# A change to a kernel

A Trainium2 kernel in Tile for eight cores. Each change is traced through the code before it is run; then its result is given, and at the end why.

## The inputs

From the reference program:

~~~python
kernel_name = 'mk_adaln_ffn_d1_seqx_r4_b1276e'
~~~

The reference program's inputs, by name, type and shape, before any split over the cores:

~~~text
x: bfloat16 [4, 512, 512]
fside_BxSxS_0: bfloat16 [4, 512, 512]
cond_512: bfloat16 [4, 128]
L0_cond_w: bfloat16 [512]
L0_cond_u: bfloat16 [512]
L0_ffn_gate_w: bfloat16 [32, 512]
L0_ffn_bias_corr: bfloat16 [32]
L0_ffn_up_w: bfloat16 [32, 256, 512]
L0_ffn_down_w: bfloat16 [32, 512, 256]
L0_ffn_shared_up_w: bfloat16 [1024, 512]
L0_ffn_shared_down_w: bfloat16 [512, 1024]
~~~

## The kernel

This version passes the check below.

~~~python
import numpy as np
from concourse import mybir
import concourse.bass as bass
from concourse.libnrt import ArmIdentity, get_dma_mask_from_physical
A = mybir.AluOpType
AF = mybir.ActivationFunctionType
BF = mybir.dt.bfloat16
F16 = mybir.dt.float16
F32 = mybir.dt.float32
I32 = mybir.dt.int32
ALL = [list(range(8))]
CORES = ("core_a", "core_b", "hbm")
LN_FLOOR = float(np.log(1e-8))
NT = 2048
DUMP = NT + 1
def input_shard_spec():
    return {
        "x": (("core_a", "core_b"), "hbm", None),
        "fside_BxSxS_0": (("core_a", "core_b"), None, None),
        "cond_512": (("core_a", "core_b"), None),
        "L0_ffn_up_w": (CORES, None, None),
        "L0_ffn_down_w": (CORES, None, None),
    }
def _consts():
    p = np.arange(128)
    ident = np.eye(128)
    notlater = -(p[:, None] >= p[None, :]).astype(np.float64)
    cb = np.concatenate([ident, notlater, np.ones((128, 128))], 1)
    hi = np.arange(32).repeat(4)[None].repeat(128, 0)
    lo = np.arange(8).repeat(4)[None].repeat(128, 0)
    tok = (np.arange(16)[None, :, None] * 128 + p[:, None, None] + 1).repeat(4, 2).reshape(128, 64)
    sel = np.zeros((128, 4, 128))
    for g in range(4):
        sel[p, g, g * 32 + p // 4] = 1
    blk = np.zeros((128, 16, 4))
    blk[p, :, p % 4] = 1
    ch = np.concatenate([hi, lo, sel.reshape(128, 512), blk.reshape(128, 64), tok], 1)
    tiny = -(np.arange(32) + 1) * 1e-30
    reset = np.ones((4, 16))
    reset[:, 0] = 0
    dump = DUMP + p[:, None] + 128 * (np.arange(8) // 4)[None, :]
    cf = np.concatenate([tiny[None].repeat(128, 0), reset.reshape(1, 64).repeat(128, 0), dump], 1)
    half = np.zeros((2, 128, 258))
    half[0, :, :256] = np.arange(256)
    half[1, :, :256] = 255 - np.arange(256)
    half[1, :, 256] = 1
    half[0, :, 257] = 1
    return cb, ch, cf, half
def kernel(tc, ins, outs):
    nc = tc.nc
    out = outs[0]
    pa_of = {arm.logical: arm.pa for arm in (ArmIdentity(k, n=128) for k in range(128))}
    ins = {k: v[tuple(slice(None) for _ in v.shape)] for k, v in ins.items()}
    cb_np, ch_np, cf_np, half_np = _consts()
    cb_d = nc.inline_tensor(cb_np.astype(mybir.dt.np(BF)), name="cb")
    ch_d = nc.inline_tensor(ch_np.astype(np.float16), name="ch")
    cf_d = nc.inline_tensor(cf_np.astype(np.float32), name="cf")
    half_d = nc.inline_tensor(half_np.astype(mybir.dt.np(BF)), name="halfc")
    x, fs, cond = ins["x"], ins["fside_BxSxS_0"], ins["cond_512"]
    w_i, u_i = ins["L0_cond_w"], ins["L0_cond_u"]
    gate, bias = ins["L0_ffn_gate_w"], ins["L0_ffn_bias_corr"]
    up_w, dn_w = ins["L0_ffn_up_w"], ins["L0_ffn_down_w"]
    sup, sdn = ins["L0_ffn_shared_up_w"], ins["L0_ffn_shared_down_w"]
    PE, ACT, DVE, POOL = (
        mybir.EngineType.PE, mybir.EngineType.Activation, mybir.EngineType.DVE, mybir.EngineType.Pool,
    )
    with (
        tc.sbuf_pool(name="sb", bufs=1) as sb,
        tc.psum_pool(name="ps", bufs=1) as ps,
        tc.tile_pool(name="dr", bufs=1, space=bass.MemoryType.DRAM) as dr,
        tc.manual_schedule(engines={PE, ACT, DVE, POOL, mybir.EngineType.SP}),
    ):
        nc.scalar.preload_act_table_set("natural_log_exp_and_others")
        pid = nc.sync.partition_id()
        hsel = nc.sync.snap(pid % 2)
        fo = sb.tile([128, 2, 512], BF, name="fo")
        fm = sb.tile([128, 2, 512], BF, name="fm")
        xs = sb.tile([128, 2, 512], BF, name="xs")
        hc = sb.tile([128, 258], BF, name="hc")
        flag = sb.tile([128, 2], F32, name="flag")
        cb = sb.tile([128, 384], BF, name="cb_s")
        ch = sb.tile([128, 736], F16, name="ch_s")
        val = sb.tile([128, 2, 64], F16, name="val")
        cf = sb.tile([128, 104], F32, name="cf_s")
        cond_b = sb.tile([128, 128], BF, name="cond_b")
        wu = sb.tile([8, 128], BF, name="wu")
        gw = sb.tile([32, 512], BF, name="gw")
        bias_b = sb.tile([128, 32], BF, name="bias_b")
        nc.scalar.dma_start(out=cond_b[:], in_=cond.to_broadcast([128, 128]))
        nc.scalar.dma_start(out=wu[0:4, :], in_=w_i.rearrange("(c p) -> c p", p=128))
        nc.scalar.dma_start(out=cb[:], in_=cb_d[:, :])
        nc.sync.dma_start(
            out=fo[:], in_=fs[0, bass.ds((1 - hsel) * 256, 256), :].rearrange("(a p) d -> p a d", p=128)
        )
        nc.sync.dma_start(out=hc[:], in_=half_d[bass.ds(hsel, 1), :, :].rearrange("o p f -> (o p) f"))
        nc.sync.dma_start(
            out=fm[:], in_=fs[0, bass.ds(hsel * 256, 256), :].rearrange("(a p) d -> p a d", p=128)
        )
        nc.sync.dma_start(out=xs[:], in_=x[0].rearrange("(a p) d -> p a d", p=128))
        nc.gpsimd.dma_start(out=wu[4:8, :], in_=u_i.rearrange("(c p) -> c p", p=128))
        nc.sync.dma_start(out=gw[:], in_=gate[:, :])
        nc.sync.dma_start(out=bias_b[:], in_=bias.unsqueeze(0).to_broadcast([128, 32]))
        ident, nlater, ones_b = cb[:, 0:128], cb[:, 128:256], cb[:, 256:384]
        sup_n = sb.tile([128, 8, 512], BF, name="sup_n")
        sdn_n = sb.tile([128, 4, 1024], BF, name="sdn_n")
        up_n = [sb.tile([128, 2, 512], BF, name=f"up_n{e}") for e in range(4)]
        dn_n = [sb.tile([128, 4, 256], BF, name=f"dn_n{e}") for e in range(4)]
        nc.sync.dma_start(out=sup_n[:], in_=sup[:, :].rearrange("(a p) d -> p a d", p=128))
        for e in range(4):
            nc.sync.dma_start(out=up_n[e][:], in_=up_w[e].rearrange("(a p) d -> p a d", p=128))
            nc.sync.dma_start(out=dn_n[e][:], in_=dn_w[e].rearrange("(a p) d -> p a d", p=128))
        nc.sync.dma_start(out=cf[:], in_=cf_d[:, :])
        nc.sync.dma_start(out=ch[:], in_=ch_d[:, 0:736])
        nc.sync.dma_start(out=val[:, 0, :], in_=ch_d[:, 736:800])
        yd = dr.tile([NT + 1 + 256, 512], BF, name="yd")
        part = dr.tile([NT + 1 + 512, 512], BF, name="part")
        zer = sb.tile([128, 2, 512], BF, name="zer")
        ones16 = sb.tile([128, 128], F16, name="ones16")
        one256 = sb.tile([128, 256], BF, name="one256")
        wrm = sb.tile([128, 256], BF, name="wrm")
        nc.vector.memset(wrm[:], 0.0)
        w_ps = ps.tile([128, 256], F32, name="w_ps", tag="tr", bufs=2)
        for q in range(12):
            nc.tensor.matmul(w_ps[:], lhsT=wrm[:, 0:128], rhs=wrm[:], start=True, stop=True)
        nc.gpsimd.memset(zer[:], 0.0)
        nc.gpsimd.memset(ones16[:], 1.0)
        nc.gpsimd.memset(one256[:], 1.0)
        nc.sync.dma_start(out=yd[DUMP : DUMP + 256, :].rearrange("(a p) d -> p a d", p=128), in_=zer[:])
        def clear(q):
            r0 = 1 + 256 * q
            nc.sync.dma_start(out=part[r0 : r0 + 256, :].rearrange("(a p) d -> p a d", p=128), in_=zer[:])
        nc.sync.dma_start(out=sdn_n[:], in_=sdn[:, :].rearrange("(a p) d -> p a d", p=128))
        for q in range(7):
            clear(q)
        s0 = sb.tile([128, 4], F32, name="s0")
        tfv = sb.tile([128, 1], F32, name="tfv")
        mixv = sb.tile([128, 2], F32, name="mixv")
        lmix = sb.tile([128, 2], F32, name="lmix")
        ewc = sb.tile([128, 4], F32, name="ewc")
        ucol = sb.tile([128, 4], F32, name="ucol")
        c30 = sb.tile([128, 1], F32, name="c30")
        nc.vector.memset(c30[:], 30.0)
        lndc = sb.tile([128, 4], F32, name="lndc")
        dcol = sb.tile([128, 4], F32, name="dcol")
        nc.vector.reduce_sum(out=s0[:, 0:1], in_=cond_b[:], axis=mybir.AxisListType.X)
        nc.vector.tensor_scalar(out=s0[:, 1:2], in0=s0[:, 0:1], scalar1=-1.0, scalar2=80.0, op0=A.mult, op1=A.min)
        nc.scalar.activation(s0[:, 2:3], s0[:, 1:2], AF.Exp)
        wu_ps = ps.tile([128, 8], BF, name="wu_ps", tag="sm")
        nc.tensor.transpose(wu_ps[:], wu[:], ident[0:8, 0:8])
        nc.scalar.activation(ewc[:], wu_ps[:, 0:4], AF.Exp)
        for q in range(4):
            nc.tensor.matmul(w_ps[:], lhsT=wrm[:, 0:128], rhs=wrm[:], start=True, stop=True)
        nc.vector.tensor_scalar(out=s0[:, 3:4], in0=s0[:, 2:3], scalar1=1.0, scalar2=None, op0=A.add)
        nc.vector.reciprocal(tfv[:], s0[:, 3:4])
        nc.vector.tensor_scalar(out=mixv[:, 0:1], in0=tfv[:], scalar1=0.5, scalar2=0.5, op0=A.mult, op1=A.add)
        nc.vector.tensor_scalar(out=mixv[:, 1:2], in0=tfv[:], scalar1=0.2, scalar2=0.8, op0=A.mult, op1=A.add)
        nc.scalar.activation(lmix[:], mixv[:], AF.Ln)
        nc.vector.tensor_scalar(out=ucol[:], in0=wu_ps[:, 4:8], scalar1=-1.0, scalar2=30.0, op0=A.mult, op1=A.add)
        nc.vector.tensor_scalar(out=lndc[:], in0=ewc[:], scalar1=-1.0, scalar2=lmix[:, 0:1], op0=A.mult, op1=A.add)
        nc.vector.tensor_scalar(out=lndc[:], in0=lndc[:], scalar1=-1e4, scalar2=None, op0=A.max)
        nc.scalar.activation(dcol[:], lndc[:], AF.Exp)
        jl = sb.tile([128, 4, 256], F32, name="jl")
        def d_jl(c, eng):
            eng.tensor_scalar(out=jl[:, c, :], in0=hc[:, 0:256], scalar1=lndc[:, c : c + 1], scalar2=None, op0=A.mult)
        nc.vector.tensor_copy(out=flag[:], in_=hc[:, 256:258])
        d_jl(0, nc.vector)
        fill = [w_ps]
        def keep_warm(n):
            for q in range(n):
                nc.tensor.matmul(fill[0][:], lhsT=wrm[:, 0:128], rhs=wrm[:], start=True, stop=True)
        idf = sb.tile([128, 128], F32, name="idf")
        ko_ps = ps.tile([128, 4, 256], BF, name="ko_ps", tag="tr", bufs=2)
        km_ps = ps.tile([128, 4, 256], BF, name="km_ps", tag="st", bufs=3)
        k_ps = ps.tile([128, 4, 256], BF, name="k_ps", tag="st", bufs=3)
        x_ps = ps.tile([128, 4, 256], BF, name="x_ps", tag="st", bufs=3)
        kmn = sb.tile([128, 2, 512], BF, name="kmn")
        xcl = sb.tile([128, 2, 512], BF, name="xcl")
        def flip(dst, src):
            for c in range(4):
                for a in range(2):
                    nc.tensor.transpose(
                        dst[:, c, a * 128 : a * 128 + 128], src[:, a, c * 128 : c * 128 + 128], ident
                    )
        flip(ko_ps, fo)
        arg = sb.tile([128, 4, 256], F32, name="arg")
        pw = sb.tile([128, 4, 256], F32, name="pw")
        car = sb.tile([128, 4, 2], F32, name="car")
        carF = sb.tile([128, 4, 2], F32, name="carF")
        fb = sb.tile([128, 2, 4, 2, 256], F32, name="fb", tag="b16b")
        fw, bw = fb[:, 0], fb[:, 1]
        so = sb.tile([128, 2, 4, 2, 256], F32, name="so", tag="b16c")
        src, own = so[:, 0], so[:, 1]
        work = sb.tile([128, 2, 4, 256], F32, name="work")
        lsg, eu = work[:, 0], work[:, 1]
        zz = sb.tile([128, 4, 256], F32, name="zz")
        y32 = sb.tile([128, 4, 256], F32, name="y32")
        y16 = sb.tile([128, 4, 256], BF, name="y16")
        kc = sb.tile([128, 4, 256], BF, name="kc")
        gT = sb.tile([128, 4, 32], F32, name="gT")
        def d_arg(c):
            nc.vector.scalar_tensor_tensor(arg[:, c, :], ko_ps[:, c, :], 30.0, jl[:, c, :], A.min, A.add)
        def a_pw(c):
            nc.scalar.activation(pw[:, c, :], arg[:, c, :], AF.Exp, accum_out=car[:, c, 1:2])
        def d_car_sum(c):
            nc.vector.scalar_tensor_tensor(
                arg[:, c, :], pw[:, c, :], 1.0, ko_ps[:, c, :], A.mult, A.mult, accum_out=car[:, c, 0:1]
            )
        def d_car(c0, n=2, summed=False):
            if not summed:
                for c in range(c0, c0 + n):
                    d_car_sum(c)
            cs = slice(c0, c0 + n)
            nc.vector.tensor_scalar(out=carF[:, cs], in0=car[:, cs], scalar1=flag[:, 0:1], scalar2=None, op0=A.mult)
            nc.vector.scalar_tensor_tensor(
                bw[:, cs, :, 255], car[:, cs], flag[:, 1:2], dcol[:, cs].unsqueeze(2).to_broadcast([128, n, 2]),
                A.mult, A.mult,
            )
        def a_src(c0, n=2):
            cs = slice(c0, c0 + n)
            nc.scalar.activation(src[:, cs, 1, :], km_ps[:, cs, :], AF.Exp)
        def a_kc(c0):
            nc.scalar.copy(kc[:, c0 : c0 + 2, :], k_ps[:, c0 : c0 + 2, :])
        def a_eu(c):
            nc.scalar.activation(eu[:, c, :], k_ps[:, c, :], AF.Relu, scale=-1.0, bias=ucol[:, c : c + 1])
            nc.scalar.activation(eu[:, c, :], eu[:, c, :], AF.Exp, scale=-1.0, bias=c30[:])
        def a_lsg(c0):
            cs = slice(c0, c0 + 2)
            nc.scalar.activation(lsg[:, cs], x_ps[:, cs], AF.Exp, scale=-1.0)
            nc.scalar.activation(lsg[:, cs], lsg[:, cs], AF.Ln, bias=1.0)
        def p_src(c):
            nc.gpsimd.tensor_tensor(out=src[:, c, 0, :], in0=src[:, c, 1, :], in1=kc[:, c, :], op=A.mult)
        def p_own(c):
            nc.gpsimd.tensor_tensor(out=own[:, c, 0, :], in0=eu[:, c, :], in1=kc[:, c, :], op=A.mult)
        def p_add(c, n):
            other = eu[:, c, :] if n else own[:, c, 0, :]
            nc.gpsimd.tensor_tensor(out=own[:, c, n, :], in0=other, in1=fw[:, c, n, :], op=A.add)
        def scan_f(c, n):
            nc.vector.tensor_tensor_scan(
                fw[:, c, n, :], dcol[:, c : c + 1].to_broadcast([128, 256]), src[:, c, n, :], carF[:, c, n : n + 1],
                A.mult, A.add,
            )
        def scan_b(c, n):
            nc.vector.tensor_tensor_scan(
                bw[:, c, n, 254::-1], src[:, c, n, 255:0:-1], dcol[:, c : c + 1].to_broadcast([128, 255]),
                bw[:, c, n, 255:256], A.add, A.mult,
            )
        sums = {}
        def add_up(c, n):
            t = ps.tile([128, 256], F32, name=f"sum{n}", tag=f"acc{n}")
            sums[c, n] = t
            terms = (own, bw)
            for q, term in enumerate(terms):
                nc.tensor.matmul(t[:], lhsT=idf[:], rhs=term[:, c, n, :], start=(q == 0), stop=(q == len(terms) - 1))
        lg_ps = ps.tile([128, 2, 32], F32, name="lg_ps", tag="sm")
        yst = {}
        def d_zz(c):
            nc.vector.scalar_tensor_tensor(zz[:, c, :], arg[:, c, :], LN_FLOOR, lsg[:, c, :], A.max, A.add)
            nc.scalar.activation(zz[:, c, :], zz[:, c, :], AF.Exp, scale=-1.0, bias=lmix[:, 1:2])
        def d_y(c, total=None):
            total = sums[c, 0][:] if total is None else total
            nc.vector.tensor_tensor(out=y32[:, c, :], in0=total, in1=zz[:, c, :], op=A.mult)
            for a in range(2):
                nc.tensor.matmul(
                    lg_ps[:, a, :], lhsT=y32[:, c, a * 128 : a * 128 + 128], rhs=gT[:, c, :],
                    start=(c == 0 and a == 0), stop=(c == 3 and a == 1), skip_group_check=True,
                )
            nc.scalar.copy(y16[:, c, :], y32[:, c, :])
        def y_flip(c):
            if c == 0:
                yst[0] = ps.tile([128, 2, 512], BF, name="y_ps", tag="st", bufs=3)
            for a in range(2):
                nc.tensor.transpose(
                    yst[0][:, a, c * 128 : c * 128 + 128], y16[:, c, a * 128 : a * 128 + 128], ident
                )
        supT = sb.tile([128, 4, 1024], BF, name="supT")
        sdnT = sb.tile([128, 8, 512], BF, name="sdnT")
        upT = [sb.tile([128, 4, 256], BF, name=f"upT{e}") for e in range(4)]
        dnT = [sb.tile([128, 2, 512], BF, name=f"dnT{e}") for e in range(4)]
        def evict(eng, dst, tp):
            if eng is nc.scalar:
                nc.scalar.copy(dst, tp)
            else:
                nc.vector.tensor_copy(out=dst, in_=tp)
        def w_sup(c, tag="tr"):
            tp = ps.tile([128, 1024], BF, name="tp", tag=tag, bufs=2 if tag == "tr" else 1)
            for q in range(8):
                nc.tensor.transpose(tp[:, q * 128 : q * 128 + 128], sup_n[:, q, c * 128 : c * 128 + 128], ident)
            return tp
        def w_sup_out(c, tp, eng=nc.scalar):
            evict(eng, supT[:, c, :], tp[:])
        def w_sdn(q2, eng=nc.scalar):
            tp = ps.tile([128, 2, 512], BF, name="tp", tag="tr", bufs=2)
            for q in range(2):
                for c in range(4):
                    hq = 2 * q2 + q
                    nc.tensor.transpose(
                        tp[:, q, c * 128 : c * 128 + 128], sdn_n[:, c, hq * 128 : hq * 128 + 128], ident
                    )
            evict(eng, sdnT[:, 2 * q2 : 2 * q2 + 2, :], tp[:])
        def w_up(e, eng=nc.scalar, tag="tr"):
            tp = ps.tile([128, 4, 256], BF, name="tp", tag=tag, bufs=2 if tag == "tr" else 1)
            for c in range(4):
                for h in range(2):
                    nc.tensor.transpose(
                        tp[:, c, h * 128 : h * 128 + 128], up_n[e][:, h, c * 128 : c * 128 + 128], ident
                    )
            evict(eng, upT[e][:], tp[:])
        def w_dn(e, eng=nc.scalar, tag="tr"):
            tp = ps.tile([128, 2, 512], BF, name="tp", tag=tag, bufs=2 if tag == "tr" else 1)
            for h in range(2):
                for c in range(4):
                    nc.tensor.transpose(
                        tp[:, h, c * 128 : c * 128 + 128], dn_n[e][:, c, h * 128 : h * 128 + 128], ident
                    )
            evict(eng, dnT[e][:], tp[:])
        keep_warm(3)
        d_arg(0)
        a_pw(0)
        nc.vector.tensor_scalar(out=kmn[:], in0=fm[:], scalar1=30.0, scalar2=None, op0=A.min)
        flip(km_ps, kmn)
        d_jl(1, nc.vector)
        flip(k_ps, fm)
        nc.gpsimd.tensor_copy(out=idf[:], in_=ident)
        d_jl(2, nc.gpsimd)
        d_jl(3, nc.gpsimd)
        d_car(0, 1)
        a_src(0, 1)
        d_arg(1)
        a_kc(0)
        a_eu(0)
        a_pw(1)
        a_src(1, 1)
        a_eu(1)
        p_src(0)
        p_own(0)
        scan_f(0, 1)
        p_add(0, 1)
        p_src(1)
        nc.vector.tensor_scalar(out=xcl[:], in0=xs[:], scalar1=-80.0, scalar2=None, op0=A.max)
        keep_warm(6)
        flip(x_ps, xcl)
        keep_warm(8)
        g_ps = ps.tile([128, 4, 32], BF, name="g_ps", tag="tr", bufs=2)
        for c in range(4):
            nc.tensor.transpose(g_ps[:, c, :], gw[:, c * 128 : c * 128 + 128], ident[0:32, 0:32])
        scan_b(0, 1)
        d_arg(2)
        d_arg(3)
        a_pw(2)
        a_pw(3)
        d_car_sum(1)
        add_up(0, 1)
        a_lsg(0)
        nc.scalar.copy(gT[:], g_ps[:])
        a_src(2)
        scan_f(0, 0)
        d_car(1, 1, True)
        p_add(0, 0)
        p_own(1)
        scan_b(0, 0)
        add_up(0, 0)
        nc.scalar.activation(arg[:, 0, :], sums[0, 1][:], AF.Ln)
        a_kc(2)
        a_eu(2)
        d_car(2)
        fill[0] = ps.tile([128, 256], F32, name="f_ps", tag="tr", bufs=2)
        keep_warm(4)
        tps = {}
        for c in range(1, 4):
            scan_f(c, 1)
            p_add(c, 1)
            if c == 1:
                p_src(2)
            scan_b(c, 1)
            d_zz(c - 1)
            if c == 1:
                a_eu(3)
                a_lsg(2)
            add_up(c, 1)
            if c > 1:
                tps[c - 2] = w_sup(c - 2)
                y_flip(c - 2)
            scan_f(c, 0)
            if c < 3:
                p_add(c, 0)
                p_own(c + 1)
            if c < 2:
                p_src(c + 2)
            nc.scalar.activation(arg[:, c, :], sums[c, 1][:], AF.Ln)
            if c < 3:
                keep_warm(2)
            d_y(c - 1)
            if c == 2:
                w_sup_out(0, tps[0])
            scan_b(c, 0)
            if c < 3:
                add_up(c, 0)
        nc.vector.tensor_tensor(out=own[:, 3, 0, :], in0=own[:, 3, 0, :], in1=fw[:, 3, 0, :], op=A.add)
        d_zz(3)
        w_sup_out(1, tps[1])
        y_flip(2)
        nc.vector.tensor_tensor(out=own[:, 3, 0, :], in0=own[:, 3, 0, :], in1=bw[:, 3, 0, :], op=A.add)
        keep_warm(4)
        d_y(3, own[:, 3, 0, :])
        y_flip(3)
        ysend = sb.tile([128, 2, 512], BF, name="ysend")
        ydv = yd[1 : NT + 1, :].rearrange("(r a p) d -> p r a d", r=8, a=2)
        wall = sb.tile([128, 8, 2, 4], F32, name="wall")
        wsend = sb.tile([128, 8, 2, 4], F32, name="wsend")
        r1 = sb.tile([128, 2, 32], F32, name="r1")
        sc = sb.tile([128, 2, 32], F32, name="sc")
        scc = sb.tile([128, 2, 8, 4], F32, name="scc")
        nc.vector.tensor_scalar(out=r1[:], in0=lg_ps[:], scalar1=-1.0, scalar2=80.0, op0=A.mult, op1=A.min)
        nc.vector.tensor_copy(out=ysend[:, 0, :], in_=yst[0][:, 0, :])
        nc.scalar.activation(r1[:], r1[:], AF.Exp)
        nc.scalar.activation(r1[:], r1[:], AF.Ln, bias=1.0)
        nc.scalar.activation(sc[:], r1[:], AF.Exp, scale=-1.0)
        nc.scalar.copy(ysend[:, 1, :], yst[0][:, 1, :])
        nc.vector.tensor_tensor(
            out=scc[:].rearrange("p a g q -> p a (g q)"), in0=sc[:],
            in1=bias_b[:].unsqueeze(1).to_broadcast([128, 2, 32]), op=A.add,
        )
        hi = sb.tile([128, 16, 2], F32, name="hi")
        pr = sb.tile([128, 16, 2], F32, name="pr")
        g1 = sb.tile([128, 16], F32, name="g1")
        g2 = sb.tile([128, 16], F32, name="g2")
        gs = sb.tile([128, 2, 8], F32, name="gs")
        sv = scc[:].rearrange("p a g (h z) -> p (a g) h z", z=2)
        nc.vector.tensor_tensor(out=hi[:], in0=sv[:, :, :, 0], in1=sv[:, :, :, 1], op=A.max)
        nc.vector.tensor_tensor(out=pr[:], in0=sv[:, :, :, 0], in1=sv[:, :, :, 1], op=A.add)
        nc.vector.tensor_tensor(out=g1[:], in0=hi[:, :, 0], in1=hi[:, :, 1], op=A.add)
        nc.vector.tensor_tensor(out=g2[:], in0=pr[:, :, 0], in1=pr[:, :, 1], op=A.max)
        nc.vector.tensor_tensor(out=gs[:].rearrange("p a g -> p (a g)"), in0=g1[:], in1=g2[:], op=A.max)
        mx = sb.tile([128, 2, 8], F32, name="mx")
        gm = sb.tile([128, 2, 8], F32, name="gm")
        mk = sb.tile([128, 2, 32], F32, name="mk")
        for a in range(2):
            nc.vector.max(mx[:, a, :], gs[:, a, :])
        nc.vector.tensor_tensor(out=gm[:], in0=gs[:], in1=mx[:, :, 3:4].to_broadcast([128, 2, 8]), op=A.is_ge)
        nc.vector.tensor_tensor(
            out=mk[:].rearrange("p a (g q) -> p (a g) q", q=4), in0=scc[:].rearrange("p a g q -> p (a g) q"),
            in1=gm[:].rearrange("p a g -> p (a g)").unsqueeze(2).to_broadcast([128, 16, 4]), op=A.mult,
        )
        nc.vector.tensor_tensor(
            out=mk[:], in0=mk[:], in1=cf[:, 0:32].unsqueeze(1).to_broadcast([128, 2, 32]), op=A.add
        )
        mx2 = sb.tile([128, 2, 8], F32, name="mx2")
        wt = sb.tile([128, 2, 32], F32, name="wt")
        wsum = sb.tile([128, 2], F32, name="wsum")
        for a in range(2):
            nc.vector.max(mx2[:, a, :], mk[:, a, :])
        for a in range(2):
            nc.vector.scalar_tensor_tensor(
                wt[:, a, :], mk[:, a, :], mx2[:, a, 3:4], sc[:, a, :], A.is_ge, A.mult, accum_out=wsum[:, a : a + 1]
            )
        nc.vector.tensor_scalar(out=wsum[:], in0=wsum[:], scalar1=1e-20, scalar2=None, op0=A.add)
        nc.vector.reciprocal(wsum[:], wsum[:])
        for a in range(2):
            nc.vector.tensor_scalar(
                out=wsend[:, :, a, :], in0=wt[:, a, :].rearrange("p (s e) -> p s e", e=4),
                scalar1=wsum[:, a : a + 1], scalar2=2.5, op0=A.mult, op1=A.mult,
            )
        hsh = sb.tile([128, 8, 256], BF, name="hsh")
        def s_up(q2, eng=nc.gpsimd):
            h_ps = ps.tile([128, 2, 256], F32, name="h_ps", tag="st", bufs=3)
            for q in range(2):
                hq = 2 * q2 + q
                for c in range(4):
                    nc.tensor.matmul(
                        h_ps[:, q, :], lhsT=supT[:, c, hq * 128 : hq * 128 + 128], rhs=y16[:, c, :],
                        start=(c == 0), stop=(c == 3),
                    )
            hr = sb.tile([128, 2, 256], BF, name="hr", bufs=2)
            nc.scalar.activation(hr[:], h_ps[:], AF.Relu)
            eng.tensor_tensor(out=hsh[:, 2 * q2 : 2 * q2 + 2, :], in0=hr[:], in1=hr[:], op=A.mult)
        ccx = tc.collective(replica_groups=ALL, shared_outs=[yd[:], wall[:]], sems=2)
        with ccx as cc:
            incy = 0
            incy += cc.remote_dma_broadcast_einops(
                ydv[:, :, 0, :], ysend[:, 0, :], remote_sem=cc.sems[0], repeat="R p d -> S p R d"
            )
            w_sup_out(2, w_sup(2))
            w_sup_out(3, w_sup(3, "acc0"))
            w_up(0, nc.scalar, "acc1")
            incw = cc.remote_dma_broadcast_einops(
                wall[:].rearrange("p r a e -> p r (a e)"), wsend[:].rearrange("p s a e -> p s (a e)"),
                remote_sem=cc.sems[1], rearrange="R p S f -> S p R f",
            )
            incy += cc.remote_dma_broadcast_einops(
                ydv[:, :, 1, :], ysend[:, 1, :], remote_sem=cc.sems[0], repeat="R p d -> S p R d"
            )
            cc.wait_inc(cc.sems[1], incw, acquire=[wall[:]])
            cc.wait_inc(cc.sems[0], incy, acquire=[yd[:]])
        fill[0] = ps.tile([128, 256], F32, name="f1_ps", tag="tr", bufs=2)
        keep_warm(8)
        s_up(0)
        wv = wall[:].rearrange("p r a e -> p (r a) e")
        wT = wall[:].rearrange("p r a e -> p e (r a)")
        mb = sb.tile([128, 4, 16], BF, name="mb")
        pb = sb.tile([128, 4, 16], BF, name="pb")
        un = sb.tile([128, 4, 16], F32, name="un")
        nc.vector.tensor_scalar(out=mb[:], in0=wT, scalar1=0.0, scalar2=None, op0=A.is_gt)
        nc.vector.tensor_tensor_scan(
            pb[:].rearrange("p e i -> p (e i)"), cf[:, 32:96], mb[:].rearrange("p e i -> p (e i)"), 0.0, A.mult, A.add
        )
        nc.scalar.copy(val[:, 1, :], wv.rearrange("p i e -> p (i e)"))
        nc.vector.tensor_scalar(out=un[:], in0=wT, scalar1=0.0, scalar2=1024.0, op0=A.is_le, op1=A.mult)
        pos_ps = ps.tile([128, 4, 16], F32, name="pos_ps", tag="sm")
        nc.tensor.matmul(pos_ps[:], lhsT=nlater, rhs=mb[:], start=True, stop=False)
        nc.tensor.matmul(pos_ps[:], lhsT=ones_b, rhs=pb[:], start=False, stop=True)
        w_dn(0)
        s_up(1)
        w_up(1, nc.scalar, "acc0")
        nc.vector.memset(zer[:, 0, 0:2], 0.0)
        clear(7)
        clear(8)
        clear(9)
        posi = sb.tile([128, 16, 4], I32, name="posi")
        ab = sb.tile([128, 2, 64], I32, name="ab")
        ah = sb.tile([128, 2, 64], F16, name="ah")
        nc.vector.tensor_tensor(out=posi[:].rearrange("p i e -> p e i"), in0=pos_ps[:], in1=un[:], op=A.add)
        pf = posi[:].rearrange("p i e -> p (i e)")
        nc.vector.tensor_scalar(out=ab[:, 1, :], in0=pf, scalar1=7, scalar2=None, op0=A.bitwise_and)
        nc.vector.tensor_scalar(out=ab[:, 0, :], in0=pf, scalar1=3, scalar2=None, op0=A.arith_shift_right)
        nc.vector.tensor_copy(out=ah[:], in_=ab[:])
        oa = sb.tile([128, 16, 32, 4], F16, name="oa")
        ob = sb.tile([128, 16, 8, 4], F16, name="ob")
        rb = sb.tile([128, 2, 16, 8, 4], F16, name="rb")
        nc.vector.tensor_tensor(
            out=ob[:], in0=ah[:, 1, :].rearrange("p (i e) -> p i e", e=4).unsqueeze(2).to_broadcast([128, 16, 8, 4]),
            in1=ch[:, 128:160].rearrange("p (b e) -> p b e", e=4).unsqueeze(1).to_broadcast([128, 16, 8, 4]),
            op=A.is_equal,
        )
        def one_hot_a(i0, n):
            nc.vector.tensor_tensor(
                out=oa[:, i0 : i0 + n],
                in0=ah[:, 0, 4 * i0 : 4 * (i0 + n)].rearrange("p (i e) -> p i e", e=4).unsqueeze(2).to_broadcast([128, n, 32, 4]),
                in1=ch[:, 0:128].rearrange("p (a e) -> p a e", e=4).unsqueeze(1).to_broadcast([128, n, 32, 4]),
                op=A.is_equal,
            )
        def weigh(s, eng):
            eng.tensor_tensor(
                out=rb[:, s], in0=ob[:],
                in1=val[:, s, :].rearrange("p (i e) -> p i e", e=4).unsqueeze(2).to_broadcast([128, 16, 8, 4]),
                op=A.mult,
            )
        tm = sb.tile([128, 2, 2, 4, 4], F16, name="tm")
        def compact(s):
            t_ps = ps.tile([128, 32], F32, name="t_ps", tag="sm")
            for i in range(16):
                nc.tensor.matmul(
                    t_ps[:], lhsT=oa[:, i].rearrange("p a e -> p (a e)"), rhs=rb[:, s, i].rearrange("p b e -> p (b e)"),
                    start=(i == 0), stop=(i == 15),
                )
            nc.vector.tensor_tensor(
                out=tm[:, s].rearrange("p h l e -> p (h l e)"), in0=t_ps[:], in1=ch[:, 672:704], op=A.mult
            )
            i_ps = ps.tile([128, 8], F32, name="i_ps", tag="sm")
            for g in range(4):
                nc.tensor.matmul(
                    i_ps[:], lhsT=ch[:, 160 + 128 * g : 288 + 128 * g],
                    rhs=tm[:, s, :, g, :], start=(g == 0), stop=(g == 3),
                )
            return i_ps
        weigh(0, nc.vector)
        one_hot_a(0, 8)
        one_hot_a(8, 8)
        i_ps = compact(0)
        emp = sb.tile([128, 8], F32, name="emp")
        idx = sb.tile([128, 8], I32, name="idx")
        wsl = sb.tile([128, 8], F32, name="wsl")
        nc.vector.scalar_tensor_tensor(emp[:], i_ps[:], 0.0, cf[:, 96:104], A.is_equal, A.mult)
        nc.vector.tensor_tensor(out=idx[:], in0=i_ps[:], in1=emp[:], op=A.add)
        xe = {}
        def gather(j):
            xe[j] = sb.tile([128, 512], BF, name="xe", bufs=8)
            nc.gpsimd.indirect_dma_start(
                out=xe[j][:], out_offset=None, in_=yd[:],
                in_offset=bass.IndirectOffsetOnAxis(ap=idx[:, j : j + 1], axis=0),
            )
        seq = (0, 4, 1, 5, 2, 6, 3, 7)
        for j in seq:
            gather(j)
        t16 = sb.tile([128, 8], F32, name="t16")
        diag = sb.tile([128, 4, 128], F16, name="diag")
        same = sb.tile([128, 2, 2, 256], BF, name="same")
        hits = sb.tile([128, 2, 2], F32, name="hits")
        idf32 = sb.tile([128, 8], F32, name="idf32")
        away = sb.tile([128, 2, 2], F32, name="away")
        sidx = sb.tile([128, 2, 2], I32, name="sidx")
        nc.vector.tensor_copy(out=t16[:], in_=i_ps[:])
        weigh(1, nc.vector)
        for q in range(2):
            for h in range(2):
                j = 2 * q + 1 + 4 * h
                nc.vector.tensor_scalar(
                    out=diag[:, 2 * q + h, :], in0=ident, scalar1=t16[:, j : j + 1], scalar2=None, op0=A.mult
                )
        def find_same(q):
            r_ps = ps.tile([128, 256], F32, name="r_ps", tag=f"acc{q}")
            nc.tensor.matmul(
                r_ps[:], lhsT=ones16[:], rhs=diag[:, 2 * q : 2 * q + 2, :].rearrange("p h f -> p (h f)"),
                start=True, stop=True,
            )
            for h in range(2):
                j = 2 * q + 4 * h
                nc.vector.scalar_tensor_tensor(
                    same[:, q, h, :], r_ps[:], t16[:, j : j + 1], one256[:], A.is_equal, A.mult,
                    accum_out=hits[:, q, h : h + 1],
                )
        w_dn(1)
        w_ps = compact(1)
        find_same(0)
        nc.vector.tensor_copy(out=wsl[:], in_=w_ps[:])
        find_same(1)
        nc.vector.tensor_tensor(out=idf32[:], in0=t16[:], in1=emp[:], op=A.add)
        leads = idf32[:].rearrange("p (h q z) -> p h q z", h=2, z=2)[:, :, :, 0]
        dumps2 = cf[:, 96:104].rearrange("p (h q z) -> p h q z", h=2, z=2)[:, :, :, 0]
        nc.vector.scalar_tensor_tensor(away[:], dumps2, 256.0, leads, A.add, A.subtract)
        nc.vector.scalar_tensor_tensor(away[:], hits[:].rearrange("p q h -> p h q"), 1.0, away[:], A.min, A.mult)
        nc.vector.tensor_tensor(out=sidx[:], in0=leads, in1=away[:], op=A.add)
        s_up(2, nc.vector)
        w_up(2)
        w_dn(2)
        w_up(3, nc.scalar, "acc0")
        acc = {}
        def s_down(a, hqs):
            if a not in acc:
                acc[a] = ps.tile([128, 512], F32, name=f"acc{a}", tag=f"acc{a}")
            for hq in hqs:
                nc.tensor.matmul(
                    acc[a][:], lhsT=hsh[:, hq, a * 128 : a * 128 + 128], rhs=sdnT[:, hq, :],
                    start=(hq == 0), stop=False,
                )
            if 7 in hqs:
                nc.tensor.matmul(acc[a][:], lhsT=ident, rhs=xs[:, a, :], start=False, stop=True)
        xeT, he = {}, {}
        SYNC = mybir.DependencyInfo(mybir.DependencyClass.Sync, mybir.DependencyReason.DATA)
        def e_flip(j):
            xt_ps = ps.tile([128, 4, 128], BF, name="xt_ps", tag="tr", bufs=2)
            xeT[j] = sb.tile([128, 4, 128], BF, name="xeT", bufs=3)
            for c in range(4):
                nc.tensor.transpose(xt_ps[:, c, :], xe[j][:, c * 128 : c * 128 + 128], ident)
            nc.vector.tensor_copy(out=xeT[j][:], in_=xt_ps[:])
        def e_up(j):
            e = j % 4
            he[j] = sb.tile([128, 2, 128], BF, name="he", bufs=3)
            hr = sb.tile([128, 2, 128], BF, name="hr2", bufs=2)
            h_ps = ps.tile([128, 2, 128], F32, name="h_ps", tag="st", bufs=3)
            for q in range(2):
                for c in range(4):
                    nc.tensor.matmul(
                        h_ps[:, q, :], lhsT=upT[e][:, c, q * 128 : q * 128 + 128], rhs=xeT[j][:, c, :],
                        start=(q == 0 and c == 0), stop=(q == 1 and c == 3), skip_group_check=True,
                    )
            nc.scalar.activation(hr[:], h_ps[:], AF.Relu)
            nc.vector.tensor_tensor(out=he[j][:], in0=hr[:], in1=hr[:], op=A.mult)
        sc_in = {}
        def e_down(j):
            o_ps = ps.tile([128, 512], F32, name="o_ps", tag="st", bufs=3)
            for q in range(2):
                nc.tensor.matmul(
                    o_ps[:], lhsT=he[j][:, q, :], rhs=dnT[j % 4][:, q, :], start=(q == 0), stop=(q == 1)
                )
            sc_in[j] = sb.tile([128, 512], BF, name="ye", bufs=8)
            nc.scalar.activation(sc_in[j][:], o_ps[:], AF.Copy, scale=wsl[:, j : j + 1])
        def e_merge(j):
            q, hj = (j % 4) // 2, j // 4
            m_ps = ps.tile([128, 512], F32, name="m_ps", tag=f"acc{hj}")
            for h in range(2):
                nc.tensor.matmul(
                    m_ps[:], lhsT=same[:, q, h, hj * 128 : hj * 128 + 128], rhs=sc_in[2 * q + 4 * h][:],
                    start=(h == 0), stop=(h == 1),
                )
            nc.vector.tensor_tensor(out=sc_in[j][:], in0=m_ps[:], in1=sc_in[j][:], op=A.add)
        prev = []
        pair = []
        def scatter(e):
            for h in range(2):
                j = e + 4 * h
                at = idx[:, j : j + 1] if e % 2 else sidx[:, h, e // 2 : e // 2 + 1]
                it = nc.gpsimd.indirect_dma_start(
                    out=part[:], out_offset=bass.IndirectOffsetOnAxis(ap=at, axis=0),
                    in_=sc_in[j][:], in_offset=None, compute_op=A.add,
                ).ins
                for before in pair:
                    tc.declare_no_dep(it, before, reason="disjoint rows")
                for before in prev:
                    tc.add_manual_dep(it, before.name, SYNC, reason="sums of two pairs")
                pair.append(it)
            if e % 2:
                prev[:] = pair
                pair.clear()
        rcv = sb.tile([128, 2, 2, 8, 256], BF, name="rcv", tag="b16b")
        pv = part[1 : NT + 1, :].rearrange("(s a p) (z d) -> a z p s d", s=8, a=2, z=2)
        fin = sb.tile([128, 2, 2, 256], BF, name="fin")
        allf = sb.tile([128, 2, 2, 8, 256], BF, name="allf", tag="b16c")
        ov = out.rearrange("b (h a p) (z d) -> a z p (b h) d", h=2, a=2, z=2)
        pieces = [(a, z) for z in range(2) for a in range(2)]
        e_flip(seq[0])
        e_flip(seq[1])
        e_up(seq[0])
        w_dn(3, nc.scalar, "acc1")
        e_up(seq[1])
        e_down(seq[0])
        e_flip(seq[2])
        e_down(seq[1])
        scatter(0)
        e_flip(seq[3])
        e_up(seq[2])
        for n in range(3, 9):
            if n + 1 < 8:
                e_flip(seq[n + 1])
            if n < 8:
                e_up(seq[n])
            e_down(seq[n - 1])
            if seq[n - 1] % 2:
                e_merge(seq[n - 1])
            if n in (4, 6, 8):
                scatter(n // 2 - 1)
        s_up(3, nc.vector)
        for q in range(4):
            w_sdn(q, (nc.scalar, nc.vector)[q % 2])
        s_down(0, range(8))
        s_down(1, range(8))
        fill[0] = ps.tile([128, 256], F32, name="f2_ps", tag="tr", bufs=2)
        keep_warm(4)
        with tc.collective(replica_groups=ALL, shared_outs=[rcv[:], allf[:]], shared_ins=[part[:], fin[:]], sems=10) as cc:
            for n, (a, z) in enumerate(pieces):
                inc = cc.remote_dma_broadcast_einops(
                    rcv[:, a, z], pv[a, z], remote_sem=cc.sems[n], local_sem=cc.sems[8],
                    rearrange="R p S d -> S p R d",
                )
                for before in prev:
                    tc.add_manual_dep(cc.last_trigger.ins, before.name, SYNC, reason="last sums")
                cc.wait_inc(cc.sems[n], inc, acquire=[rcv[:, a, z]])
            for n, (a, z) in enumerate(pieces):
                for r in range(8):
                    nc.tensor.matmul(
                        acc[a][:, z * 256 : z * 256 + 256], lhsT=ident, rhs=rcv[:, a, z, r, :], start=False,
                        stop=(r == 7), skip_group_check=True,
                    )
                if a == 0:
                    nc.scalar.copy(fin[:, a, z, :], acc[a][:, z * 256 : z * 256 + 256])
                else:
                    nc.vector.tensor_copy(out=fin[:, a, z, :], in_=acc[a][:, z * 256 : z * 256 + 256])
                for arm in tc.SwitchCoreId([POOL], n=128):
                    rank = arm.logical % 8
                    first = pa_of[arm.logical - rank]
                    mask = get_dma_mask_from_physical(arm.pa.phys, first.phys)
                    if rank:
                        cc.remote_dma(
                            allf[:, a, z, rank, :], fin[:, a, z, :], remote_sem=cc.sems[4 + n], local_sem=cc.sems[9],
                            pid=first.pnc, routing_id=first.rid, dma_engine_mask=mask,
                        )
            cc.wait_inc(
                cc.sems[8], 4 * nc.gpsimd.remote_dma_broadcast_local_sem_inc, acquire_for_writing=[part[:]],
                block_collective=True,
            )
            for arm in tc.SwitchCoreId([POOL, mybir.EngineType.SP], n=128):
                rank = arm.logical % 8
                first = pa_of[arm.logical - rank]
                if rank:
                    done = 4 * get_dma_mask_from_physical(arm.pa.phys, first.phys).bit_count()
                    cc.wait_inc(cc.sems[9], done, acquire_for_writing=[fin[:]], block_collective=True)
                else:
                    chip = [pa_of[arm.logical + r].phys for r in range(1, 8)]
                    inc = sum(get_dma_mask_from_physical(q, first.phys).bit_count() for q in chip)
                    for n, (a, z) in enumerate(pieces):
                        nc.sync.dma_start(out=ov[a, z][:, 0], in_=fin[:, a, z, :])
                        cc.wait_inc(cc.sems[4 + n], inc, acquire=[allf[:, a, z]])
                        nc.sync.dma_start(out=ov[a, z][:, 1:8], in_=allf[:, a, z, 1:8])
~~~

## The check

Each version is built for the chip and then run in the instruction-level simulator with its race detector on. The run must end, and the outputs must be finite and agree with the reference within bounds. A version can fail by a data race, a semaphore race, a deadlock, NaN or inf, wrong values, a read of memory that it has not written, or a refusal by the build. The simulator fills memory that was never written with NaN and refuses most reads of bytes that still belong to an earlier tile. Tile gives a tile its slot at its first write; tiles of one tag take their slots in the order in which the code first writes them, while other ready work may be reordered; a deadlock over slots is found when the kernel is built.

## Change 1, to the kernel above

~~~diff
--- before.py
+++ after.py
@@ -8,6 +8,7 @@
 F16 = mybir.dt.float16
 F32 = mybir.dt.float32
 I32 = mybir.dt.int32
+I16 = mybir.dt.int16
 ALL = [list(range(8))]
 CORES = ("core_a", "core_b", "hbm")
 LN_FLOOR = float(np.log(1e-8))
@@ -54,6 +55,7 @@
     cb_np, ch_np, cf_np, half_np = _consts()
     cb_d = nc.inline_tensor(cb_np.astype(mybir.dt.np(BF)), name="cb")
     ch_d = nc.inline_tensor(ch_np.astype(np.float16), name="ch")
+    ci_d = nc.inline_tensor((ch_np[:, 0:160] * np.array([8] * 128 + [1] * 32)).astype(np.int16), name="ci")
     cf_d = nc.inline_tensor(cf_np.astype(np.float32), name="cf")
     half_d = nc.inline_tensor(half_np.astype(mybir.dt.np(BF)), name="halfc")
     x, fs, cond = ins["x"], ins["fside_BxSxS_0"], ins["cond_512"]
@@ -80,6 +82,7 @@
         flag = sb.tile([128, 2], F32, name="flag")
         cb = sb.tile([128, 384], BF, name="cb_s")
         ch = sb.tile([128, 736], F16, name="ch_s")
+        ci = sb.tile([128, 160], I16, name="ci_s")
         val = sb.tile([128, 2, 64], F16, name="val")
         cf = sb.tile([128, 104], F32, name="cf_s")
         cond_b = sb.tile([128, 128], BF, name="cond_b")
@@ -110,9 +113,10 @@
             nc.sync.dma_start(out=up_n[e][:], in_=up_w[e].rearrange("(a p) d -> p a d", p=128))
             nc.sync.dma_start(out=dn_n[e][:], in_=dn_w[e].rearrange("(a p) d -> p a d", p=128))
         nc.sync.dma_start(out=cf[:], in_=cf_d[:, :])
-        nc.sync.dma_start(out=ch[:], in_=ch_d[:, 0:736])
+        nc.sync.dma_start(out=ch[:, 160:736], in_=ch_d[:, 160:736])
+        nc.sync.dma_start(out=ci[:], in_=ci_d[:, :])
         nc.sync.dma_start(out=val[:, 0, :], in_=ch_d[:, 736:800])
-        yd = dr.tile([NT + 1 + 256, 512], BF, name="yd")
+        yd = dr.tile([NT + 1, 512], BF, name="yd")
         part = dr.tile([NT + 1 + 512, 512], BF, name="part")
         zer = sb.tile([128, 2, 512], BF, name="zer")
         ones16 = sb.tile([128, 128], F16, name="ones16")
@@ -120,12 +124,12 @@
         wrm = sb.tile([128, 256], BF, name="wrm")
         nc.vector.memset(wrm[:], 0.0)
         w_ps = ps.tile([128, 256], F32, name="w_ps", tag="tr", bufs=2)
-        for q in range(12):
+        for q in range(13):
             nc.tensor.matmul(w_ps[:], lhsT=wrm[:, 0:128], rhs=wrm[:], start=True, stop=True)
         nc.gpsimd.memset(zer[:], 0.0)
         nc.gpsimd.memset(ones16[:], 1.0)
         nc.gpsimd.memset(one256[:], 1.0)
-        nc.sync.dma_start(out=yd[DUMP : DUMP + 256, :].rearrange("(a p) d -> p a d", p=128), in_=zer[:])
+        nc.sync.dma_start(out=yd[0:1, :], in_=zer[0:1, 0, :])
         def clear(q):
             r0 = 1 + 256 * q
             nc.sync.dma_start(out=part[r0 : r0 + 256, :].rearrange("(a p) d -> p a d", p=128), in_=zer[:])
@@ -169,19 +173,22 @@
             for q in range(n):
                 nc.tensor.matmul(fill[0][:], lhsT=wrm[:, 0:128], rhs=wrm[:], start=True, stop=True)
         idf = sb.tile([128, 128], F32, name="idf")
-        ko_ps = ps.tile([128, 4, 256], BF, name="ko_ps", tag="tr", bufs=2)
+        ko_ps = [
+            ps.tile([128, 2, 256], BF, name="ko0_ps", tag="tr", bufs=2), ps.tile([128, 2, 256], BF, name="ko1_ps", tag="acc0")
+        ]
         km_ps = ps.tile([128, 4, 256], BF, name="km_ps", tag="st", bufs=3)
         k_ps = ps.tile([128, 4, 256], BF, name="k_ps", tag="st", bufs=3)
         x_ps = ps.tile([128, 4, 256], BF, name="x_ps", tag="st", bufs=3)
         kmn = sb.tile([128, 2, 512], BF, name="kmn")
         xcl = sb.tile([128, 2, 512], BF, name="xcl")
-        def flip(dst, src):
-            for c in range(4):
+        def flip(dst, src, c0=0, n=4):
+            for c in range(c0, c0 + n):
                 for a in range(2):
                     nc.tensor.transpose(
-                        dst[:, c, a * 128 : a * 128 + 128], src[:, a, c * 128 : c * 128 + 128], ident
+                        dst[:, c - c0, a * 128 : a * 128 + 128], src[:, a, c * 128 : c * 128 + 128], ident
                     )
-        flip(ko_ps, fo)
+        flip(ko_ps[0], fo, 0, 2)
+        flip(ko_ps[1], fo, 2, 2)
         arg = sb.tile([128, 4, 256], F32, name="arg")
         pw = sb.tile([128, 4, 256], F32, name="pw")
         car = sb.tile([128, 4, 2], F32, name="car")
@@ -198,12 +205,12 @@
         kc = sb.tile([128, 4, 256], BF, name="kc")
         gT = sb.tile([128, 4, 32], F32, name="gT")
         def d_arg(c):
-            nc.vector.scalar_tensor_tensor(arg[:, c, :], ko_ps[:, c, :], 30.0, jl[:, c, :], A.min, A.add)
+            nc.vector.scalar_tensor_tensor(arg[:, c, :], ko_ps[c // 2][:, c % 2, :], 30.0, jl[:, c, :], A.min, A.add)
         def a_pw(c):
             nc.scalar.activation(pw[:, c, :], arg[:, c, :], AF.Exp, accum_out=car[:, c, 1:2])
         def d_car_sum(c):
             nc.vector.scalar_tensor_tensor(
-                arg[:, c, :], pw[:, c, :], 1.0, ko_ps[:, c, :], A.mult, A.mult, accum_out=car[:, c, 0:1]
+                arg[:, c, :], pw[:, c, :], 1.0, ko_ps[c // 2][:, c % 2, :], A.mult, A.mult, accum_out=car[:, c, 0:1]
             )
         def d_car(c0, n=2, summed=False):
             if not summed:
@@ -408,6 +415,8 @@
         wall = sb.tile([128, 8, 2, 4], F32, name="wall")
         wsend = sb.tile([128, 8, 2, 4], F32, name="wsend")
         r1 = sb.tile([128, 2, 32], F32, name="r1")
+        mk = sb.tile([128, 2, 32], F32, name="mk")
+        nc.gpsimd.tensor_copy(out=mk[:], in_=cf[:, 0:32].unsqueeze(1).to_broadcast([128, 2, 32]))
         sc = sb.tile([128, 2, 32], F32, name="sc")
         scc = sb.tile([128, 2, 8, 4], F32, name="scc")
         nc.vector.tensor_scalar(out=r1[:], in0=lg_ps[:], scalar1=-1.0, scalar2=80.0, op0=A.mult, op1=A.min)
@@ -432,17 +441,14 @@
         nc.vector.tensor_tensor(out=g2[:], in0=pr[:, :, 0], in1=pr[:, :, 1], op=A.max)
         nc.vector.tensor_tensor(out=gs[:].rearrange("p a g -> p (a g)"), in0=g1[:], in1=g2[:], op=A.max)
         mx = sb.tile([128, 2, 8], F32, name="mx")
-        gm = sb.tile([128, 2, 8], F32, name="gm")
-        mk = sb.tile([128, 2, 32], F32, name="mk")
+        gm = sb.tile([128, 2, 8], I32, name="gm")
         for a in range(2):
             nc.vector.max(mx[:, a, :], gs[:, a, :])
         nc.vector.tensor_tensor(out=gm[:], in0=gs[:], in1=mx[:, :, 3:4].to_broadcast([128, 2, 8]), op=A.is_ge)
-        nc.vector.tensor_tensor(
-            out=mk[:].rearrange("p a (g q) -> p (a g) q", q=4), in0=scc[:].rearrange("p a g q -> p (a g) q"),
-            in1=gm[:].rearrange("p a g -> p (a g)").unsqueeze(2).to_broadcast([128, 16, 4]), op=A.mult,
-        )
-        nc.vector.tensor_tensor(
-            out=mk[:], in0=mk[:], in1=cf[:, 0:32].unsqueeze(1).to_broadcast([128, 2, 32]), op=A.add
+        nc.vector.copy_predicated(
+            mk[:].rearrange("p a (g q) -> p (a g) q", q=4),
+            gm[:].rearrange("p a g -> p (a g)").unsqueeze(2).to_broadcast([128, 16, 4]),
+            scc[:].rearrange("p a g q -> p (a g) q"),
         )
         mx2 = sb.tile([128, 2, 8], F32, name="mx2")
         wt = sb.tile([128, 2, 32], F32, name="wt")
@@ -515,27 +521,25 @@
         clear(7)
         clear(8)
         clear(9)
-        posi = sb.tile([128, 16, 4], I32, name="posi")
-        ab = sb.tile([128, 2, 64], I32, name="ab")
-        ah = sb.tile([128, 2, 64], F16, name="ah")
+        posi = sb.tile([128, 16, 4], I16, name="posi")
+        ah = sb.tile([128, 2, 64], I16, name="ah")
         nc.vector.tensor_tensor(out=posi[:].rearrange("p i e -> p e i"), in0=pos_ps[:], in1=un[:], op=A.add)
         pf = posi[:].rearrange("p i e -> p (i e)")
-        nc.vector.tensor_scalar(out=ab[:, 1, :], in0=pf, scalar1=7, scalar2=None, op0=A.bitwise_and)
-        nc.vector.tensor_scalar(out=ab[:, 0, :], in0=pf, scalar1=3, scalar2=None, op0=A.arith_shift_right)
-        nc.vector.tensor_copy(out=ah[:], in_=ab[:])
+        nc.vector.tensor_scalar(out=ah[:, 1, :], in0=pf, scalar1=7, scalar2=None, op0=A.bitwise_and)
+        nc.vector.tensor_scalar(out=ah[:, 0, :], in0=pf, scalar1=32760, scalar2=None, op0=A.bitwise_and)
         oa = sb.tile([128, 16, 32, 4], F16, name="oa")
         ob = sb.tile([128, 16, 8, 4], F16, name="ob")
         rb = sb.tile([128, 2, 16, 8, 4], F16, name="rb")
         nc.vector.tensor_tensor(
             out=ob[:], in0=ah[:, 1, :].rearrange("p (i e) -> p i e", e=4).unsqueeze(2).to_broadcast([128, 16, 8, 4]),
-            in1=ch[:, 128:160].rearrange("p (b e) -> p b e", e=4).unsqueeze(1).to_broadcast([128, 16, 8, 4]),
+            in1=ci[:, 128:160].rearrange("p (b e) -> p b e", e=4).unsqueeze(1).to_broadcast([128, 16, 8, 4]),
             op=A.is_equal,
         )
         def one_hot_a(i0, n):
             nc.vector.tensor_tensor(
                 out=oa[:, i0 : i0 + n],
                 in0=ah[:, 0, 4 * i0 : 4 * (i0 + n)].rearrange("p (i e) -> p i e", e=4).unsqueeze(2).to_broadcast([128, n, 32, 4]),
-                in1=ch[:, 0:128].rearrange("p (a e) -> p a e", e=4).unsqueeze(1).to_broadcast([128, n, 32, 4]),
+                in1=ci[:, 0:128].rearrange("p (a e) -> p a e", e=4).unsqueeze(1).to_broadcast([128, n, 32, 4]),
                 op=A.is_equal,
             )
         def weigh(s, eng):
@@ -563,20 +567,20 @@
                 )
             return i_ps
         weigh(0, nc.vector)
-        one_hot_a(0, 8)
-        one_hot_a(8, 8)
+        for q in range(4):
+            one_hot_a(4 * q, 4)
         i_ps = compact(0)
         emp = sb.tile([128, 8], F32, name="emp")
         idx = sb.tile([128, 8], I32, name="idx")
         wsl = sb.tile([128, 8], F32, name="wsl")
-        nc.vector.scalar_tensor_tensor(emp[:], i_ps[:], 0.0, cf[:, 96:104], A.is_equal, A.mult)
-        nc.vector.tensor_tensor(out=idx[:], in0=i_ps[:], in1=emp[:], op=A.add)
+        gidx = sb.tile([128, 8], I32, name="gidx")
+        nc.vector.tensor_copy(out=gidx[:], in_=i_ps[:])
         xe = {}
         def gather(j):
             xe[j] = sb.tile([128, 512], BF, name="xe", bufs=8)
             nc.gpsimd.indirect_dma_start(
                 out=xe[j][:], out_offset=None, in_=yd[:],
-                in_offset=bass.IndirectOffsetOnAxis(ap=idx[:, j : j + 1], axis=0),
+                in_offset=bass.IndirectOffsetOnAxis(ap=gidx[:, j : j + 1], axis=0),
             )
         seq = (0, 4, 1, 5, 2, 6, 3, 7)
         for j in seq:
@@ -613,13 +617,16 @@
         find_same(0)
         nc.vector.tensor_copy(out=wsl[:], in_=w_ps[:])
         find_same(1)
+        nc.vector.scalar_tensor_tensor(emp[:], t16[:], 0.0, cf[:, 96:104], A.is_equal, A.mult)
         nc.vector.tensor_tensor(out=idf32[:], in0=t16[:], in1=emp[:], op=A.add)
         leads = idf32[:].rearrange("p (h q z) -> p h q z", h=2, z=2)[:, :, :, 0]
         dumps2 = cf[:, 96:104].rearrange("p (h q z) -> p h q z", h=2, z=2)[:, :, :, 0]
         nc.vector.scalar_tensor_tensor(away[:], dumps2, 256.0, leads, A.add, A.subtract)
         nc.vector.scalar_tensor_tensor(away[:], hits[:].rearrange("p q h -> p h q"), 1.0, away[:], A.min, A.mult)
         nc.vector.tensor_tensor(out=sidx[:], in0=leads, in1=away[:], op=A.add)
+        nc.vector.tensor_copy(out=idx[:], in_=idf32[:])
         s_up(2, nc.vector)
+        s_up(3, nc.vector)
         w_up(2)
         w_dn(2)
         w_up(3, nc.scalar, "acc0")
@@ -700,7 +707,7 @@
         e_flip(seq[0])
         e_flip(seq[1])
         e_up(seq[0])
-        w_dn(3, nc.scalar, "acc1")
+        w_dn(3, nc.vector, "acc1")
         e_up(seq[1])
         e_down(seq[0])
         e_flip(seq[2])
@@ -718,14 +725,11 @@
                 e_merge(seq[n - 1])
             if n in (4, 6, 8):
                 scatter(n // 2 - 1)
-        s_up(3, nc.vector)
         for q in range(4):
             w_sdn(q, (nc.scalar, nc.vector)[q % 2])
         s_down(0, range(8))
         s_down(1, range(8))
-        fill[0] = ps.tile([128, 256], F32, name="f2_ps", tag="tr", bufs=2)
-        keep_warm(4)
-        with tc.collective(replica_groups=ALL, shared_outs=[rcv[:], allf[:]], shared_ins=[part[:], fin[:]], sems=10) as cc:
+        with tc.collective(replica_groups=ALL, shared_outs=[rcv[:], allf[:]], shared_ins=[], sems=10) as cc:
             for n, (a, z) in enumerate(pieces):
                 inc = cc.remote_dma_broadcast_einops(
                     rcv[:, a, z], pv[a, z], remote_sem=cc.sems[n], local_sem=cc.sems[8],
~~~

### Trace

1. The hunks in diff order.
- `I16`, `ci_d` and tile `ci` [128,160] are added (320 B per partition).
- `ch` is loaded for columns 160:736 only.
- `yd` shrinks to 2049 rows; its dump-row fill becomes a fill of row 0.
- The first warm loop goes from 12 to 13 matmuls.
- `ko_ps` splits into `ko0_ps` (tag tr) and `ko1_ps` (tag acc0); `flip`, `d_arg` and `d_car_sum` are re-indexed.
- `mk` is preset on GpSimd, `gm` becomes I32, and mult plus add becomes `copy_predicated`.
- `posi` and `ah` become I16 and `ab` goes.
- The one-hots compare with `ci`, in four calls of 4.
- `gidx` feeds the gathers; `emp` and `idx` come later, from `t16`.
- `s_up(3)` moves earlier, `w_dn(3)` evicts on Vector, and the `f2_ps` warm-up goes.
- `shared_ins` becomes empty.

2. Constants. `ch` is laid out as hi 0:128, lo 128:160, sel 160:672, blk 672:736, tok 736:800. The remaining reads of `ch` are `160 + 128 * g : 288 + 128 * g` (last end 672) and `672:704`. Both lie inside the loaded 160:736. Columns 0:160 are now read only through `ci`, filled by `nc.sync.dma_start(out=ci[:], in_=ci_d[:, :])`. The multiplier has 128+32 = 160 entries, so hi becomes 0, 8, …, 248 and lo stays 0..7. No unwritten byte is read.

3. Does int16 hold the positions? `pos_ps` is the inclusive block count minus the later-or-equal count, which gives the number of earlier selected tokens, 0..2047. `un` adds 1024 for an unselected token, so the largest value is below 3072. `& 7` gives lo. `& 32760` clears the low three bits: position 13 gives 8 and 5; position 255 gives 248 and 7; position 1024 gives 1024, which matches no hi constant. The old code compared position >> 3 with 0..31, which is the same predicate. The Trainium skill's page on DVE scalar operands says bit-vector mode passes raw bits; these are non-negative 16-bit values, and the following comparison is exact in fp32. All operands are SBUF on Vector. Calls at i0 = 0, 4, 8, 12 with n = 4 cover blocks 0..15 before `compact(0)`.

4. Row 0 of `yd`. An empty slot has `i_ps` = 0, so `gidx` = 0 and the gather reads `yd[0]`. Who writes that row? `nc.sync.dma_start(out=yd[0:1, :], in_=zer[0:1, 0, :])`, after the GpSimd memset of `zer`. The remote rows are `yd[1 : NT + 1]`, 1..2048, and the largest token is 15*128+127+1 = 2048, the last row of 2049. The row holds zeros, so an empty slot stays finite and its weight is 0. Bounds and initialisation both hold.

5. Scatter indices. `t16` copies `i_ps`; then `emp` = (t16 == 0)*dump, `idf32` = t16 + emp, `idx` = int(idf32). Vector writes `emp` directly before the add and `idx` before any `scatter`. Dump rows begin at DUMP = 2049 and reach 2049+127+128 = 2304; `away` adds 256, up to 2560. `part` has 2561 rows. `find_same` still compares raw `t16`, as before. The last readers of `i_ps` are the `gidx` and `t16` copies, both ahead of `compact(1)`, which takes tag sm again.

6. Routing. `mk` is preset from `cf[:, 0:32]`, SBUF to SBUF on GpSimd, after `cf` is loaded. `copy_predicated` then overwrites the lanes where `gm` is 1. Formerly a chosen lane was scc − about 1e-30, which at ordinary sigmoid-plus-bias magnitudes rounds to scc; an unchosen lane was the tiny value, as now. `gm` is written as int32 0/1, with a zero-step broadcast of 4 giving [128,16,4], matching `mk` and `scc`. All operands start at partition 0. The later `max` and `is_ge` read the same numbers.

7. The split of `ko_ps`. PSUM keeps tr 2, sm 1, st 3, acc0 1, acc1 1 = 8 banks. `ko1_ps` is 2*256*2 = 1024 B, within one bank. Index c = 0..3 maps to (0,0), (0,1), (1,0), (1,1), and `flip` writes `dst[:, c - c0]`, so the contents agree.

8. Can acc0 deadlock? `ko1_ps` is read by `d_arg(2)`, `d_arg(3)` and, inside `d_car(2)`, by `d_car_sum(2)` and `d_car_sum(3)`. The next acc0 tile is `sum0`, first written by `add_up(0, 0)`, which is printed before `d_car(2)`. TensorE must therefore stall there until Vector runs `d_car(2)`. Does that Vector work need anything behind the stall? It needs `pw` from `a_pw(2)` and `a_pw(3)`, earlier on ScalarE, plus `flag` and `dcol`. Vector's preceding instruction is `scan_b(0, 0)`, whose inputs are `src`, `dcol` and the carry. Between `add_up(0, 0)` and `d_car(2)` stand only ScalarE instructions: the Ln of `sums[0, 1]` (acc1, completed by the earlier `add_up(0, 1)`), `a_kc(2)` and `a_eu(2)`, both reading `k_ps`, already flipped. The first reader of `sums[0, 0]` is `d_y(0)`, after `d_car(2)` on Vector. The waits form a chain: ScalarE, Vector, release, TensorE. A release depends on all accessors of the tile, those printed later included, so the slot is not overwritten early. First-write order on acc0 is `ko1`, then `sum0`. No cycle.

9. Tag tr. `w_ps` is last written by `keep_warm(8)` before `g_ps`; `ko0_ps` is last read by `d_car_sum(1)`; `f_ps` follows. The two slots serve this sequence.

10. `s_up(3, nc.vector)` now follows `s_up(2)`. `supT` is complete by the ccx block, `y16` after `d_y(3)`, and `hsh` 6:8 is unique. Its st tile is drained at once by Relu. `w_dn(3)` on Vector copies PSUM to SBUF, legal, in acc1 after `find_same(1)` has read its tile. Dropping `f2_ps` removes only dummy writes.

11. `shared_ins=[]`. Could the send read `part` before the sums finish? The loop `for before in prev` puts a SYNC edge from the last pair's four scatters to each `cc.last_trigger.ins`; each of those four has edges from the first pair's four. All eight sums precede each trigger. `fin` is written inside the block by the copy printed directly ahead of `remote_dma`, whose source operand is that slice. The first collective sends `ysend` and `wsend` without any `shared_ins`. The local-semaphore waits remain: four broadcasts on `sems[8]`, and 4 times the mask's bit count on `sems[9]`. Nothing rewrites `part`, and each `fin` slice is written once. Whether the builder wants `acquire_for_writing=[part[:]]` to name a declared shared input is not visible in the printed lines, and the Trainium skill does not say.

12. Forecast. No fault was followed to a failure. The riskiest new access is the reuse of acc0 by `sum0` before the printed readers of `ko1_ps`, closed by `d_car(2)` depending only on earlier work. The empty `shared_ins` carries the remaining doubt, with the SYNC edges closing its data order. The version is expected to pass.

Verdict before the run: it passes the check (chance of passing: 73 in 100).

### Result

The version passed the check.

## Why change 1 passed

A near version read memory that it had not written, or went out of bounds:

~~~text
concourse.bass_interp.WorkerFailure: Worker process crashed during simulation: 1 (exit code 1), 8 (exit code 1)
Worker 1 raised ValueError: Out of bounds access - some indices were bigger than the bounds check: 2048. The first is 2550 as a uint32, in I-672.
(The other workers' errors are in this exception's `raised`, and on stderr.)
~~~

From that version to this one:

~~~diff
--- before.py
+++ after.py
@@ -527,5 +527,5 @@
         pf = posi[:].rearrange("p i e -> p (i e)")
         nc.vector.tensor_scalar(out=ah[:, 1, :], in0=pf, scalar1=7, scalar2=None, op0=A.bitwise_and)
-        nc.vector.tensor_scalar(out=ah[:, 0, :], in0=pf, scalar1=2040, scalar2=None, op0=A.bitwise_and)
+        nc.vector.tensor_scalar(out=ah[:, 0, :], in0=pf, scalar1=32760, scalar2=None, op0=A.bitwise_and)
         oa = sb.tile([128, 16, 32, 4], F16, name="oa")
         ob = sb.tile([128, 16, 8, 4], F16, name="ob")
~~~

The easiest place to break is the mask that replaces the old shift by 3. `un` adds 1024 to an unselected token's count of earlier selected tokens, so `posi` can reach 1024 + 2047 = 3071, which needs bits 0 to 11. The rule comes from the code: after masking, an unselected token must match none of the constants 0, 8, …, 248 in `ci`.

`scalar1=32760` keeps bits 3 to 14, so a value from 2048 to 3071 stays at 2048 or more and matches nothing. That is the old test, position >> 3 compared with 0 to 31.

The near version's 2040 keeps bits 3 to 10 and loses 2048. An unselected token with count 1024 + k, k below 256, gives 2048 + k, is masked into 0 to 248 and lands in slot k. `compact(0)` adds token numbers that share a slot, so two valid numbers can sum past 2048. The message gives 2550 against a bound of 2048, the last row of the 2049-row `yd`. That an expert had 1024 or more selected tokens is inferred, but the two versions differ in this line only. The instruction I-672 is likely one of the gathers that read `gidx`.

On a chip. No chip run of this version is shown, and a pass in the simulator leaves that open.

The trace in hindsight. The forecast was right. Step 3 decided it: it bounded unselected values below 3072, kept them in int16 and showed that `& 32760` is the predicate of the old >> 3. It tried 1024 but no value from 2048 up, where the near version's mask fails, and step 12 named acc0 as the riskiest place.

One sentence is false. Step 3 says "All operands are SBUF on Vector", yet the add that writes `posi` reads `pos_ps`, which is in PSUM; it is that instruction's only PSUM input.

The pass settles, for the build and simulator, the doubts about the empty `shared_ins` with `acquire_for_writing=[part[:]]` in step 11 and about the acc0 slot order in step 8. No step rested on a guess.

To carry over. When a shift followed by an equality test is replaced by a bit mask, check that the mask keeps every bit above those shifted out, up to the top bit of the largest value, including any offset added to push unwanted entries out of range. Here 1024 + 2047 needs the 2048 bit.
